# A change to a kernel

A Trainium2 kernel in raw Bass. Each change is traced through the code before it is run; then its result is given, and at the end why.

## The inputs

From the reference program:

~~~python
kernel_name = 'mk_decoder_postln_d1_seqx_r8_991e30'
~~~

The reference program's inputs, by name, type and shape:

~~~text
x: float32 [64, 128, 128]
ctx_768: float32 [64, 77, 96]
mask_BxS2_bf1: bool [64, 77]
L0_attn_W_qkv: float32 [128, 384]
L0_attn_b_qkv: float32 [384]
L0_attn_W_proj: float32 [128, 128]
L0_attn_b_proj: float32 [128]
L0_xattn_Wq: float32 [128, 128]
L0_xattn_Wk: float32 [96, 128]
L0_xattn_Wv: float32 [96, 128]
L0_xattn_Wo: float32 [128, 128]
L0_ffn_phi_w: float32 [2048, 128]
L0_ffn_phi_b: float32 [2048]
L0_ffn_expert_w: float32 [64, 128, 128]
L0_ffn_expert_b: float32 [64, 128]
~~~

## The kernel

This version passes the check below. Parts that the changes do not touch are left out, as marked.

~~~python
from contextlib import ExitStack
import numpy as np
import concourse.bass as bass
from concourse import mybir
ALU = mybir.AluOpType
ACT = mybir.ActivationFunctionType
X = mybir.AxisListType.X
F32 = mybir.dt.float32
F32R = mybir.dt.float32r
F16 = mybir.dt.float16
BF16 = mybir.dt.bfloat16
U8 = mybir.dt.uint8
B, S, D = 64, 128, 128
TOKENS = B * S
J, JP, CD = 77, 78, 96
HEADS, HD = 16, 8
SCALE = float(HD) ** -0.5
EXPERTS, SLOTS = 64, 32
NP = EXPERTS * SLOTS
MADE = SLOTS // 2
EPS = 1e-5
# ... lines 22 to 33 stand in the diff
    def __init__(self, i, c):
        self.known = isinstance(i, int)
        self.par = c % 2
        self.half = i + c // 2
        self.n = i * 2 + c
    def __sub__(self, s):
        return Item(self.half, self.par - s)
    def __add__(self, s):
        return Item(self.half, self.par + s)
    def within(self, n):
        return not self.known or 0 <= self.n < n
    def after(self, per, c):
        return self.n * per + c
    def turn(self, per, c):
        return self.half * per + c
def steps(eng, n, lag, step, ahead=0, unroll=4):
    lo = (lag + 3) // 2
    hi = lo + (n - ahead - 2 * lo) // unroll * (unroll // 2)
    for k in range(2 * lo):
        step(Item(k // 2, k % 2))
    with eng.Fori(0, (hi - lo) // (unroll // 2)) as i:
        for c in range(unroll):
            step(Item(i * (unroll // 2) + lo, c))
    for k in range(2 * hi, n + lag):
        step(Item(k // 2, k % 2))
def reach(eng, sem, value):
    if not isinstance(value, int) or value > 0:
        eng.wait_ge(sem, value)
class Store:
    def __init__(self, nc, ctx, stage):
        self.nc, self.ctx, self.stage = nc, ctx, stage
    def sb(self, name, shape, dt=F32):
        return self.ctx.enter_context(self.nc.sbuf_tensor(f"{self.stage}_{name}", shape, dt))
    def ps(self, name, shape, dt=F32):
        return self.ctx.enter_context(self.nc.psum_tensor(f"{self.stage}_{name}", shape, dt))
    def sem(self, name):
        return self.ctx.enter_context(self.nc.semaphore(f"{self.stage}_{name}"))
def setup(nc, io, w):
    with ExitStack() as ctx:
        st = Store(nc, ctx, "setup")
# ... lines 74 to 76 left out
        bproj = st.sb("bproj", [1, 128])
        brep = st.sb("brep", [128, 2, 128])
        ones = st.sb("ones", [128, 128])
# ... lines 80 to 87 stand in the diff
        cross_loads = [(w.xq, io["xq"]), (w.xk, io["xk"]), (w.xv, io["xv"]), (w.xo, io["xo"])]
        @block.sync
# ... lines 90 to 99 stand in the diff
                act.dma_start(dst[:], src).then_inc(cross_loaded, 16)
            act.wait_ge(rep, 1)
            act.activation(warm[:], ones[:, 0:1], ACT.Exp)
# ... lines 103 to 112 stand in the diff
                dve.tensor_scalar(brep[:, n, :], ones[:], bqkv[:, c:c + 1], None, ALU.mult).then_inc(rep, 1)
            dve.tensor_copy(w.ident16[:], w.ident)
            dve.tensor_scalar(w.neg_ident[:], w.ident, -1.0, None, ALU.mult)
            dve.wait_ge(cross_loaded, 16 * len(cross_loads))
            dve.tensor_scalar(w.xqs[:], w.xq[:], SCALE, None, ALU.mult)
            dve.wait_ge(folded, 1)
# ... lines 119 to 123 left out
            dve.tensor_copy(w.b2[:], pb[:, 128:256]).then_inc(evac, 1)
        @block.tensor
        def _(pe):
# ... lines 127 to 135 left out
def attention(nc, io, w):
    GB = 4
    GROUPS = B // GB
    x_in = io["x"].rearrange("(q b s) d -> q s b d", q=4, s=S)
    with ExitStack() as ctx:
        st = Store(nc, ctx, "attn")
# ... lines 142 to 148 left out
        mx = st.sb("mx", [128, GB])
        nb = [st.sb(f"nb{i}", [128, GB]) for i in range(2)]
        pr = [st.sb(f"pr{i}", [128, 512]) for i in range(2)]
        sums = [st.sb(f"sums{i}", [128, GB]) for i in range(2)]
        pT = [st.sb(f"pT{i}", [128, 512]) for i in range(2)]
        rinv = st.sb("rinv", [128, GB])
        y = [st.sb(f"y{i}", [128, GB, 128]) for i in range(2)]
        stats = st.sb("stats", [128, GB, 6])
        mv = [st.sb(f"mv{i}", [128, GB, 2]) for i in range(2)]
        veps = st.sb("veps", [128, GB])
        rstd = [st.sb(f"rstd{i}", [128, GB]) for i in range(2)]
        shift = [st.sb(f"shift{i}", [128, GB]) for i in range(2)]
        psU, psS, psT, psX = (st.ps(n, [128, 512]) for n in ("U", "S", "T", "X"))
        psO = [st.ps(f"O{i}", [128, 512]) for i in range(2)]
        psV = st.ps("V", [128, 2, 512])
        V = psV[:, :, 0:258].rearrange("p i (b e) -> p i b e", b=2)
        xT_loaded = [st.sem("xT_loaded0"), st.sem("xT_loaded1")]
        x_loaded = [st.sem(f"x_loaded{q}") for q in range(4)]
        (u_made, v_made, s_made, uT_ready, v_ready, rb_ready, a_ready, f_ready, p_ready, pT_made, pT_ready,
         o_made, mv_ready, rstd_ready, shift_ready, x1_ready, x1T_made, x1T_kept, low_ready, band_done, f2_done,
         mx_done, y_chain, pool_chain) = (
            st.sem(n) for n in ("u_made", "v_made", "s_made", "uT_ready", "v_ready", "rb_ready", "a_ready",
# ... lines 171 to 176 stand in the diff
        def groups(k, lag):
            return [k - lag] if 0 <= k - lag < GROUPS else []
        STEPS = range(GROUPS + 5)
        @block.gpsimd
        def _(pool):
# ... lines 182 to 184 left out
            for k in STEPS:
                for g in groups(k, 1):
                    pool.wait_ge(band_done, 3 * g + 1)
                    pool.tensor_tensor(band[4][:], band[1][:], band[2][:], ALU.add).then_inc(low_ready, 1)
                for g in groups(k, 3):
                    pool.wait_ge(mv_ready, g + 1)
                    pool.tensor_tensor(veps[:], mv[g % 2][:, :, 1], w.eps[:, 0:GB], ALU.add).then_inc(pool_chain, 1)
                    pool.wait_ge(pool_chain, g + 1)
                    reach(pool, x1_ready, g - 1)
                    pool.tensor_tensor(rstd[g % 2][:], veps[:], w.neg_half[:, 0:GB], ALU.pow).then_inc(rstd_ready, 1)
        @block.sync
        def _(sync):
# ... lines 197 to 202 stand in the diff
                for g in groups(k, 0):
                    pe.wait_ge(xT_loaded[g % 2], 16 * (g // 2 + 1))
                    reach(pe, uT_ready, g)
# ... lines 206 to 211 left out
                    ins.then_inc(v_made, 1)
# ... lines 213 to 242 left out
        def _(act):
            for k in STEPS:
# ... lines 245 to 269 left out
                for g in groups(k, 1):
# ... lines 271 to 273 left out
                    for b in range(GB):
                        c = slice(b * 128, (b + 1) * 128)
                        ins = act.activation(pr[g % 2][:, c], f2[g % 2][:, c], ACT.Exp, bias=nb[g % 2][:, b:b + 1],
                                             scale=0.5, accum_out=sums[g % 2][:, b:b + 1])
# ... lines 278 to 288 stand in the diff
                    reach(dve, f_ready, g)
                    av = a[g % 2][:]
                    dve.tensor_scalar(band[0][:], av, T_095, 2.0, ALU.is_gt, ALU.add)
                    dve.tensor_scalar(band[1][:], av, T_025, -1.4, ALU.is_lt, ALU.mult)
                    dve.tensor_scalar(band[2][:], av, T_01, -0.4, ALU.is_lt, ALU.mult).then_inc(band_done, 1)
                for g in groups(k, 0):
                    dve.wait_ge(v_made, g + 1)
                    reach(dve, a_ready, g)
                    dve.tensor_scalar(rb[:].rearrange("p (i b) -> p i b", i=2), V[:, :, :, 128], w.beta[:], SCALE,
                                      ALU.add, ALU.mult).then_inc(rb_ready, 1)
# ... lines 299 to 326 left out
                for g in groups(k, 1):
# ... lines 328 to 335 left out
                    dve.tensor_tensor(f2[g % 2][:], band[5][:], av, ALU.mult).then_inc(f2_done, 1)
# ... lines 337 to 339 left out
                for g in groups(k, 3):
                    dve.wait_ge(rstd_ready, g + 1)
                    reach(dve, x1_ready, g - 1)
                    dve.scalar_tensor_tensor(out=shift[g % 2][:], in0=mv[g % 2][:, :, 0], scalar=-1.0,
                                             in1=rstd[g % 2][:], op0=ALU.mult, op1=ALU.mult).then_inc(shift_ready, 1)
                for g in groups(k, 1):
                    dve.wait_ge(mx_done, g + 1)
                    dve.tensor_scalar(nb[g % 2][:], mx[:], -0.5, None, ALU.mult).then_inc(f_ready, 1)
# ... lines 348 to 368 stand in the diff
        stats = st.sb("stats", [128, 6])
        mv = [st.sb(f"mv{i}", [128, 2]) for i in range(2)]
# ... lines 371 to 654 stand in the diff
        diff = st.sb("diff", [128, 16, 128])
        psW = st.ps("W", [128, NP])
        diff_done, w_made, wh_done = (st.sem(n) for n in ("diff_done", "w_made", "wh_done"))
# ... lines 658 to 663 left out
        def _(dve):
# ... lines 665 to 676 left out
        def _(pe):
# ... lines 678 to 683 left out
        def _(act):
# ... lines 685 to 689 left out
def gather_slots(nc, io, w, psX):
    TILES = TOKENS // 128
    UNITS = 2 * TILES
    KEEPS = 3
    with ExitStack() as ctx:
        st = Store(nc, ctx, "gather")
        mx = [st.sb(f"mx{i}", [128, 2, 16], F32R) for i in range(2)]
# ... lines 697 to 711 left out
        stored = [st.sem(f"stored{i}") for i in range(KEEPS)]
# ... lines 713 to 719 left out
        def _(sync):
# ... lines 721 to 728 left out
        def _(pe):
# ... lines 730 to 758 left out
        def _(act):
# ... lines 760 to 784 left out
        def _(dve):
# ... lines 786 to 825 left out
        st = Store(nc, ctx, "expert")
        xt = st.sb("xt", [128, 4, 512])
        stats = st.sb("stats", [128, 16, 6])
        mv = st.sb("mv", [128, 16, 2])
        veps = st.sb("veps", [128, 16])
        rstd = st.sb("rstd", [128, 16])
# ... lines 832 to 836 left out
        psT = st.ps("T", [128, 16, 128])
# ... lines 838 to 848 left out
            def statistics(c):
                dve.wait_ge(t_made, c + 1)
                for k in PARTS[c]:
                    ins = dve.bn_stats(stats[:, k, :], psT[:, k, :])
                ins.then_inc(st_done, 1)
                dve.wait_ge(st_done, c + 1)
                dve.memset(w.scratch[:], 0.0)
                for k in PARTS[c]:
                    ins = dve.bn_aggr(mv[:, k, :], stats[:, k, :])
                ins.then_inc(mv_ready, 1)
            def normalise(c):
                dve.wait_ge(rstd_ready, c + 1)
                for k in PARTS[c]:
                    ins = dve.tensor_scalar(n[:, k, :], psT[:, k, :], mv[:, k, 0:1], rstd[:, k:k + 1],
                                            ALU.subtract, ALU.mult)
                ins.then_inc(n_ready, 1)
# ... lines 865 to 940 left out
def mix_slots(nc, w, out):
    TILES = TOKENS // 128
    UNITS = 2 * TILES
    READS = 3
    with ExitStack() as ctx:
        st = Store(nc, ctx, "mix")
        read = [st.sb(f"read{i}", [128, 2, 16, 32]) for i in range(READS)]
        high = [st.sb(f"high{i}", [128, 16]) for i in range(2)]
        less = [st.sb(f"less{i}", [128, 2, 16, 32]) for i in range(2)]
        mx = [st.sb(f"mx{i}", [128, 16], F32R) for i in range(2)]
        e = [st.sb(f"e{i}", [128, 16, EXPERTS]) for i in range(2)]
        sums = [st.sb(f"sums{i}", [128, 16]) for i in range(2)]
# ... lines 953 to 956 left out
        stats = st.sb("stats", [128, 6])
        mv = [st.sb(f"mv{i}", [128, 2]) for i in range(2)]
        veps = st.sb("veps", [128, 1])
        rstd = [st.sb(f"rstd{i}", [128, 1]) for i in range(2)]
        shift = [st.sb(f"shift{i}", [128, 1]) for i in range(2)]
        res = [st.sb(f"res{i}", [128, 2, 128]) for i in range(2)]
        psL = [st.ps(f"L{i}", [128, 2, 512]) for i in range(2)]
        psT = st.ps("T", [128, 8, 128])
# ... lines 965 to 969 left out
        y_done, st_done, mv_ready, ve_done, rstd_ready, shift_ready, res_ready = (
            st.sem(n) for n in ("y_done", "st_done", "mv_ready", "ve_done", "rstd_ready", "shift_ready", "res_ready"))
        loaded = [st.sem(f"loaded{i}") for i in range(READS)]
        stored = [st.sem("stored0"), st.sem("stored1")]
# ... lines 974 to 997 left out
        def _(pe):
            for k in ORDER:
                for t in tiles(k, 0):
                    at = slice(t * 128, t * 128 + 128)
# ... lines 1002 to 1030 left out
        def _(act):
# ... lines 1032 to 1052 left out
        def _(dve):
            def invert_sums(u):
                dve.wait_ge(e_ready, u + 1)
                dve.tensor_reduce(sums[u % 2][:], e[u % 2][:], X, ALU.add).then_inc(sum_done, 1)
                dve.wait_ge(sum_done, u + 1)
                reach(dve, c_ready, u - 1)
                dve.reciprocal(rinv[u % 2][:], sums[u % 2][:]).then_inc(rinv_ready, 1)
# ... lines 1060 to 1085 left out
        def _(pool):
            def divide(u):
                pool.wait_ge(rinv_ready, u + 1)
                reach(pool, cT_made, u - 1)
                pool.tensor_tensor(cc[u % 2][:], e[u % 2][:],
                                   rinv[u % 2][:].unsqueeze(2).to_broadcast([128, 16, EXPERTS]), ALU.mult)\
                    .then_inc(c_ready, 1)
            for k in ORDER:
# ... lines 1094 to 1102 left out
                for t in tiles(k, 7):
# ... lines 1104 to 1107 left out
                    pool.tensor_tensor(rstd[t % 2][:], veps[:], w.neg_half[:, 0:1], ALU.pow).then_inc(rstd_ready, 1)
                    pool.wait_ge(rstd_ready, t + 1)
# ... lines 1110 to 1113 left out
def decoder_block(nc, io, out):
    with ExitStack() as ctx:
        st = Store(nc, ctx, "kept")
        w = Weights()
        w.xres = st.sb("xres", [128, TOKENS])
# ... lines 1119 to 1133 stand in the diff
        with ExitStack() as first:
            sf = Store(nc, first, "first")
            w.x1T = sf.sb("x1T", [128, TOKENS])
            w.m, w.w2a, w.b2 = sf.sb("m", [128, 128]), sf.sb("w2a", [128, 129]), sf.sb("b2", [128, 128])
# ... lines 1138 to 1147 stand in the diff
        w.yk = w.phi
        w.kept = nc.dram_tensor("kept_logits", (TOKENS, 2, SLOTS - MADE, 32), F32, kind="Internal").ap()
# ... lines 1150 to 1162 left out
def kernel(**inputs):
    import concourse.bacc as bacc
    from concourse.bass_utils import run_bass_kernel_spmd
    get = lambda name: np.asarray(inputs[name])
# ... lines 1167 to 1177 stand in the diff
    }
    nc = bacc.Bacc("TRN2", target_bir_lowering=False, num_devices=1)
    arrays, io = {}, {}
    for name, a in host.items():
        a = np.ascontiguousarray(a)
        arrays[f"in_{name}"] = a
        io[name] = nc.dram_tensor(f"in_{name}", a.shape, mybir.dt.from_np(a.dtype), kind="ExternalInput").ap()
# ... lines 1185 to 1188 left out
~~~

## The check

Each version is built for the chip and then run in the instruction-level simulator with its race detector on. The run must end, and the outputs must be finite and agree with the reference within bounds. A version can fail by a data race, a semaphore race, a deadlock, NaN or inf, wrong values, a read of memory that it has not written, or a refusal by the build. The simulator fills memory that was never written with NaN and refuses most reads of bytes that still belong to an earlier tile. The race detector takes semaphore waits and drains, with what follows from them, as order. Queue order serves between TensorE's matmuls and transposes, except in the row-tile case below; on another engine it does not order a compute instruction's write after an earlier compute instruction's read, whatever the distance. It also counts as data races, when nothing orders them, two engines on one PSUM bank and 32-partition quadrant, reads included; two matmuls from different row tiles of one tiling mode into one bank and quadrant; and two Pool instructions in which different Q7 cores both read or both write the same 16 partitions, the cores being counted from each operand's start partition. A wait on an engine's compute instruction covers its earlier compute instructions. Most reads of SBUF or PSUM bytes last written under another tensor's name are refused, padding included.

## Change 1, to the kernel above

~~~diff
--- before.py
+++ after.py
@@ -22,12 +22,12 @@
 FILL = float(np.uint32(0x7F7F0000).view(np.float32))
 T_01, T_025, T_085, T_095 = (float(np.float32(np.log(p / (1 - p)))) for p in (0.1, 0.25, 0.85, 0.95))
 ROWS = range(0, 128, 32)
-C_IDENT, C_HEAD, C_SEL, C_END = 0, 128, 132, 136
+C_IDENT, C_ROW, C_SEL, C_END = 0, 128, 129, 133
 def constants():
     k = np.arange(128)
     c = np.zeros((128, C_END), np.float32)
-    c[:, C_IDENT:C_HEAD] = np.eye(128)
-    c[:, C_HEAD:C_SEL] = (k[:, None] % 32) // HD == np.arange(4)[None, :]
+    c[:, C_IDENT:C_ROW] = np.eye(128)
+    c[:, C_ROW] = k % 32 == 3
     c[:, C_SEL:C_END] = k[:, None] % 32 == np.arange(4)[None, :]
     return c
 class Item:
@@ -80,8 +80,8 @@
         warm = st.sb("warm", [128, 1])
         pa = st.ps("pa", [128, 512])
         pb = st.ps("pb", [128, 512])
-        loaded, cross_loaded, mask_clear, rep, folded, evac = (
-            st.sem(n) for n in ("loaded", "cross_loaded", "mask_clear", "rep", "folded", "evac"))
+        loaded, cross_loaded, rep, folded, evac = (
+            st.sem(n) for n in ("loaded", "cross_loaded", "rep", "folded", "evac"))
         block = ctx.enter_context(nc.Block())
         loads = [(wT, io["w_qkvT"].rearrange("(c e) d -> e c d", c=3)), (wproj, io["w_proj"]), (bqkv, io["b_qkv"]),
                  (bproj, io["b_proj"]), (w.consts, io["consts"])]
@@ -90,10 +90,7 @@
         def _(sync):
             for dst, src in loads:
                 sync.dma_start(dst[:], src).then_inc(loaded, 16)
-            sync.wait_ge(mask_clear, 1)
-            for p in ROWS:
-                sync.dma_start(w.mask[p:p + 1, :], io["mask"]).then_inc(w.mask_loaded, 16)
-            sync.dma_start(w.maskT[:], io["maskT"]).then_inc(w.mask_loaded, 16)
+            sync.dma_start(w.mask[:], io["mask"]).then_inc(w.mask_loaded, 16)
         @block.scalar
         def _(act):
             for dst, src in cross_loads:
@@ -103,10 +100,8 @@
         @block.vector
         def _(dve):
             dve.memset(ones[:], 1.0).then_inc(rep, 1)
-            dve.memset(w.mask[:].bitcast(mybir.dt.uint32), 0).then_inc(mask_clear, 1)
             dve.memset(w.neg_half[:], -0.5)
             dve.memset(w.eps[:], EPS)
-            dve.memset(w.ones16[:], 1.0)
             dve.wait_ge(loaded, 16 * len(loads))
             dve.wait_ge(rep, 1)
             for n, c in enumerate((0, 2)):
@@ -171,6 +166,7 @@
                                 "f_ready", "p_ready", "pT_made", "pT_ready", "o_made", "mv_ready",
                                 "rstd_ready", "shift_ready", "x1_ready", "x1T_made", "x1T_kept", "low_ready",
                                 "band_done", "f2_done", "mx_done", "y_chain", "pool_chain"))
+        fill_made = st.sem("fill_made")
         block = ctx.enter_context(nc.Block())
         def residual(g):
             return slice(g * 512, (g + 1) * 512)
@@ -197,6 +193,9 @@
             for g in range(GROUPS):
                 reach(sync, s_made, g - 1)
                 sync.dma_start(xTg[g % 2][:], io["xT"][:, residual(g)]).then_inc(xT_loaded[g % 2], 16)
+                if g == 1:
+                    sync.wait_ge(fill_made, 1)
+                    sync.dma_start(w.fill_by_batch, w.fills[:]).then_inc(w.fill_stored, 16)
         @block.tensor
         def _(pe):
             for k in STEPS:
@@ -278,11 +277,9 @@
                     ins.then_inc(p_ready, 1)
         @block.vector
         def _(dve):
-            dve.wait_ge(w.mask_loaded, 16 * (len(ROWS) + 1))
-            dve.tensor_scalar(w.fillT[:], w.maskT[:], 1.0, FILL, ALU.subtract, ALU.mult)
-            dve.memset(w.fill[:].rearrange("a (b t) -> a b t", t=JP)[:, :, J], -FILL)
-            dve.tensor_scalar(w.fill[:].rearrange("a (b t) -> a b t", t=JP)[:, :, 0:J],
-                              w.mask[:].rearrange("a (b t) -> a b t", t=J), 1.0, FILL, ALU.subtract, ALU.mult)
+            dve.wait_ge(w.mask_loaded, 16)
+            dve.memset(w.fills[:, J:JP], -FILL)
+            dve.tensor_scalar(w.fills[:, 0:J], w.mask[:], 1.0, FILL, ALU.subtract, ALU.mult).then_inc(fill_made, 1)
             for k in STEPS:
                 for g in groups(k, 1):
                     dve.wait_ge(a_ready, g + 1)
@@ -348,21 +345,18 @@
 def attend_context(nc, io, w):
     PAIRS = B // 2
     HW = 4 * JP
+    WIDE = 256 + 2 * JP
     with ExitStack() as ctx:
         st = Store(nc, ctx, "cross")
         cg = [st.sb(f"cg{i}", [CD, 2 * JP]) for i in range(2)]
-        qkh = [st.sb(f"qkh{i}", [128, 256 + 2 * JP], F32R) for i in range(2)]
-        qkl = [st.sb(f"qkl{i}", [128, 256 + 2 * JP], F32R) for i in range(2)]
-        fp = [st.sb(f"fp{i}", [128, 2, JP], BF16) for i in range(2)]
-        fb = [st.sb(f"fb{i}", [J, 2]) for i in range(2)]
-        kbh = [st.sb(f"kbh{i}", [128, 2, 4, JP], F32R) for i in range(2)]
-        kbl = [st.sb(f"kbl{i}", [128, 2, 4, JP], F32R) for i in range(2)]
-        vd = [st.sb(f"vd{i}", [128, 8, 160]) for i in range(2)]
+        qk = [st.sb(f"qk{i}", [128, 2, WIDE], F32R) for i in range(2)]
+        pack = [st.sb(f"pack{i}", [128, 4, WIDE], F32R) for i in range(2)]
+        vd = [st.sb(f"vd{i}", [128, 8, 160]) for i in range(3)]
         od = st.sb("od", [128, 160])
         mx = [st.sb(f"mx{i}", [128, 128], F32R) for i in range(2)]
         pick = st.sb("pick", [128, 4, JP], F32R)
         mT = st.sb("mT", [128, 128], F32R)
-        pT = st.sb("pT", [128, 4, 4, 128])
+        pT = [st.sb(f"pT{i}", [128, 4, 4, 128]) for i in range(2)]
         rs = st.sb("rs", [128, 128])
         oT = [st.sb(f"oT{i}", [128, 128]) for i in range(2)]
         y = [st.sb(f"y{i}", [128, 128]) for i in range(2)]
@@ -371,284 +365,280 @@
         veps = st.sb("veps", [128, 1])
         rstd = [st.sb(f"rstd{i}", [128, 1]) for i in range(2)]
         xp = [st.sb(f"xp{i}", [128, 128]) for i in range(2)]
+        halves = nc.dram_tensor("cross_halves", (2, 2, 128, WIDE), F32, kind="Internal").ap()
         psS = st.ps("S", [128, 2, 512])
         psP = st.ps("P", [J, 4, 4, 128])
         psO = st.ps("O", [128, 2, 128])
         psM = st.ps("M", [128, 512])
-        QUERY, KEY, BOTH = slice(0, 256), slice(256, 256 + 2 * JP), slice(0, 256 + 2 * JP)
+        QUERY, KEY = slice(0, 256), slice(256, WIDE)
         c_loaded = [st.sem("c_loaded0"), st.sem("c_loaded1")]
-        qk_made, qkh_ready, qkl_ready, kbh_ready, kbl_ready, v_made, vd_ready, fp_ready, fb_ready = (
-            st.sem(n) for n in ("qk_made", "qkh_ready", "qkl_ready", "kbh_ready", "kbl_ready", "v_made", "vd_ready",
-                                "fp_ready", "fb_ready"))
+        stored = [st.sem("stored0"), st.sem("stored1")]
+        packed = [st.sem("packed0"), st.sem("packed1")]
+        qk_made, high_ready, low_ready, v_made, vd_ready = (
+            st.sem(n) for n in ("qk_made", "high_ready", "low_ready", "v_made", "vd_ready"))
         s_made, mx_ready, m_made, mT_ready, t_made, e_ready, av_made, rs_ready, oT_ready = (
             st.sem(n) for n in ("s_made", "mx_ready", "m_made", "mT_ready", "t_made", "e_ready", "av_made", "rs_ready",
                                 "oT_ready"))
-        pj_made, y_done, st_done, mv_ready, ve_done, rstd_ready, x2_ready, xT_made, xh_ready, xl_ready = (
+        pj_made, y_done, st_done, mv_ready, ve_done, rstd_ready, x2_ready, x2_kept, xT_made, xh_ready, xl_ready = (
             st.sem(n) for n in ("pj_made", "y_done", "st_done", "mv_ready", "ve_done", "rstd_ready", "x2_ready",
-                                "xT_made", "xh_ready", "xl_ready"))
-        consts_set = st.sem("consts_set")
+                                "x2_kept", "xT_made", "xh_ready", "xl_ready"))
+        pack_set, consts_set, od_set = st.sem("pack_set"), st.sem("consts_set"), st.sem("od_set")
         block = ctx.enter_context(nc.Block())
-        def earlier(r, b, s):
-            return r + (b - s) // 2, (b - s) % 2
+        PACKS = 6 * 16
+        STEPS = range(-2, B + 3)
+        def is_batch(n):
+            return 0 <= n < B
         def blocks(t):
             return t.rearrange("j c (h e) -> j c h e", e=40)[:, :, :, 0:8]
+        def tokens(n):
+            return slice(n * 128, n * 128 + 128)
         @block.sync
         def _(sync):
             sync.dma_start(w.phi[:], io["phi"].rearrange("(c r) d -> r c d", r=128)).then_inc(w.phi_loaded, 16)
             sync.dma_start(w.bias[:], io["phi_b"]).then_inc(w.phi_loaded, 16)
-            def step(r):
-                if r.within(PAIRS):
-                    reach(sync, v_made, r.after(1, -1))
-                    sync.dma_start(cg[r.par][:], io["ctxT"][:, bass.ds(r.n * 2 * JP, 2 * JP)])\
-                        .then_inc(c_loaded[r.par], 16)
-            steps(sync, PAIRS, 0, step)
+            def load_context(r):
+                reach(sync, v_made, r - 1)
+                sync.dma_start(cg[r % 2][:], io["ctxT"][:, r * 2 * JP:(r + 1) * 2 * JP]).then_inc(c_loaded[r % 2], 16)
+            load_context(0)
+            sync.wait_ge(pack_set, 2)
+            sync.wait_ge(w.fill_stored, 16)
+            for r in range(PAIRS):
+                if r + 1 < PAIRS:
+                    load_context(r + 1)
+                reach(sync, t_made, 2 * r - 2)
+                own = pack[r % 2][:].bitcast(F32)
+                fill = w.fill[r:r + 1].unsqueeze(1).to_broadcast([4, 4, 2 * JP])
+                sync.dma_start(own[3:128:32, :, KEY], fill).then_inc(packed[r % 2], 16)
+                sync.wait_ge(low_ready, r + 1)
+                sync.dma_start(halves[r % 2].rearrange("h p c -> p h c"), qk[r % 2][:].bitcast(F32))\
+                    .then_inc(stored[r % 2], 16)
+                sync.wait_ge(stored[r % 2], 16 * (r // 2 + 1))
+                high, low = (halves[r % 2, i].rearrange("(e q) c -> e q c", q=4) for i in range(2))
+                for j, cols, src in ((0, slice(0, WIDE), high), (1, QUERY, low), (1, KEY, high), (2, QUERY, high),
+                                     (2, KEY, low)):
+                    sync.dma_start(own[j:128:4, :, cols], src[:, :, cols]).then_inc(packed[r % 2], 16)
         @block.tensor
         def _(pe):
-            pe.wait_ge(consts_set, 1)
-            def queries_keys(r, _):
-                pe.wait_ge(c_loaded[r.par], r.turn(16, 16))
-                pe.matmul(psM[:, QUERY], w.xqs[:], w.x1T[:, bass.ds(r.n * 256, 256)], start=True, stop=True)
-                pe.matmul(psM[:, KEY], w.xk[:], cg[r.par][:], start=True, stop=True).then_inc(qk_made, 1)
-            def own_values(r, _):
+            held = []
+            def take_bank(reader, count):
+                for sem, value in held:
+                    pe.wait_ge(sem, value)
+                held[:] = [(reader, count)]
+            def queries_keys(r):
+                take_bank(low_ready, r + 1)
+                pe.wait_ge(c_loaded[r % 2], 16 * (r // 2 + 1))
+                pe.matmul(psM[:, QUERY], w.xqs[:], w.x1T[:, r * 256:(r + 1) * 256], start=True, stop=True)
+                pe.matmul(psM[:, KEY], w.xk[:], cg[r % 2][:], start=True, stop=True).then_inc(qk_made, 1)
+            def own_values(r):
+                take_bank(vd_ready, r + 1)
                 for b in range(2):
-                    ins = pe.matmul(psM[0:J, b * 128:(b + 1) * 128], cg[r.par][:, b * JP:b * JP + J], w.xv[:],
+                    ins = pe.matmul(psM[0:J, b * 128:(b + 1) * 128], cg[r % 2][:, b * JP:b * JP + J], w.xv[:],
                                     start=True, stop=True)
                 ins.then_inc(v_made, 1)
-            def turn_max(r, b):
-                pe.wait_ge(mx_ready, r.after(4, 2 * b + 2))
-                pe.matmul(psM[:, 0:128], mx[b][:], w.neg_ident[:], start=True, stop=True).then_inc(m_made, 1)
-            def project(r, b):
-                pe.wait_ge(oT_ready, r.after(2, b + 1))
-                pe.matmul(psM[:, 0:128], oT[b][:], w.xo[:], start=True, stop=True).then_inc(pj_made, 1)
-            def turn_x2(r, b):
-                pe.wait_ge(x2_ready, r.after(2, b + 1))
-                pe.transpose(psM[:, 0:128], xp[b][:], w.ident).then_inc(xT_made, 1)
-            USES = [(project, y_done, 2, 0), (queries_keys, qkl_ready, 0, None), (turn_max, mT_ready, 1, 0),
-                    (turn_x2, xl_ready, 2, 0), (project, y_done, 2, 1), (own_values, vd_ready, 0, None),
-                    (turn_max, mT_ready, 1, 1), (turn_x2, xl_ready, 2, 1)]
-            def use_bank(k, n):
-                make, _, lag, b = USES[n]
-                if not (k - lag).within(PAIRS):
-                    return
-                for back in range(1, 17):
-                    m = n - back
-                    _, read, lag_m, b_m = USES[m % 8]
-                    r = k - lag_m + m // 8
-                    if r.within(PAIRS):
-                        pe.wait_ge(read, r.after(1, 1) if b_m is None else r.after(2, b_m + 1))
-                        break
-                make(k - lag, b)
-            def scores(r, b, half):
-                if b == 0 and half == 0:
-                    pe.wait_ge(fp_ready, r.after(1, 1))
-                    pe.wait_ge(kbh_ready, r.after(1, 1))
-                    pe.wait_ge(kbl_ready, r.after(1, 1))
-                reach(pe, mx_ready, r.after(4, 2 * b + half))
-                bc = slice(b * 128, b * 128 + 128)
-                for i in range(2):
-                    g = 32 * (2 * half + i)
-                    gr = slice(g, g + 32)
-                    out = psS[:, i, 0:HW]
-                    kh_, kl_ = kbh[r.par][gr, b, :, :], kbl[r.par][gr, b, :, :]
-                    pe.matmul(out, qkh[r.par][gr, bc], kh_, start=True, stop=False)
-                    pe.matmul(out, qkl[r.par][gr, bc], kh_, start=False, stop=False)
-                    pe.matmul(out, qkh[r.par][gr, bc], kl_, start=False, stop=False)
-                    fill = fp[r.par][g:g + 1, b, :].unsqueeze(1).to_broadcast([1, 4, JP])
-                    ins = pe.matmul(out, w.ones16[g:g + 1, :], fill, start=False, stop=True)
+            def turn_max(n):
+                pe.wait_ge(mx_ready, 2 * n + 2)
+                take_bank(mT_ready, n + 1)
+                pe.matmul(psM[:, 0:128], mx[n % 2][:], w.neg_ident[:], start=True, stop=True).then_inc(m_made, 1)
+            def project(n):
+                pe.wait_ge(oT_ready, n + 1)
+                take_bank(y_done, n + 1)
+                pe.matmul(psM[:, 0:128], oT[n % 2][:], w.xo[:], start=True, stop=True).then_inc(pj_made, 1)
+            def turn_x2(n):
+                pe.wait_ge(x2_ready, n + 1)
+                take_bank(xl_ready, n + 1)
+                pe.transpose(psM[:, 0:128], xp[n % 2][:], w.ident).then_inc(xT_made, 1)
+            def scores(n, half):
+                r, b = n // 2, n % 2
+                if n % 2 == 0 and half == 0:
+                    pe.wait_ge(packed[r % 2], PACKS * (r // 2 + 1))
+                reach(pe, mx_ready, 2 * n + half)
+                for q in range(4):
+                    for i in range(2):
+                        g = 32 * (2 * half + i)
+                        row = pack[r % 2][g:g + 32, q, :]
+                        ins = pe.matmul(psS[:, i, q * JP:(q + 1) * JP], row[:, b * 128:b * 128 + 128],
+                                        row[:, 256 + b * JP:256 + (b + 1) * JP], start=True, stop=True,
+                                        skip_group_check=True)
                 ins.then_inc(s_made, 1)
-            def turned_scores(r, b):
-                reach(pe, e_ready, r.after(4, 2 * b))
-                bc = slice(b * 128, b * 128 + 128)
-                for h in range(4):
-                    for n, (ks, qs) in enumerate(((kbh, qkh), (kbl, qkh), (kbh, qkl))):
-                        for g in range(4):
-                            gr = slice(32 * g, 32 * g + 32)
-                            pe.matmul(psP[:, g, h, :], ks[r.par][gr, b, h, 0:J], qs[r.par][gr, bc],
-                                      start=(h == 0 and n == 0), stop=False, skip_group_check=True)
-                pe.wait_ge(mT_ready, r.after(2, b + 1))
-                for h in range(4):
-                    for g in range(4):
-                        gr = slice(32 * g, 32 * g + 32)
-                        ins = pe.matmul(psP[:, g, h, :], pick[gr, h, 0:J], mT[gr, :], start=False, stop=True,
+            def turned_scores(n):
+                r, b = n // 2, n % 2
+                reach(pe, e_ready, n)
+                for q in range(4):
+                    for i in range(4):
+                        row = pack[r % 2][32 * i:32 * i + 32, q, :]
+                        pe.matmul(psP[:, i, q, :], row[:, 256 + b * JP:256 + b * JP + J], row[:, b * 128:b * 128 + 128],
+                                  start=(q == 0), stop=False, skip_group_check=True)
+            def shift(n):
+                pe.wait_ge(mT_ready, n + 1)
+                for q in range(4):
+                    for i in range(4):
+                        gr = slice(32 * i, 32 * i + 32)
+                        ins = pe.matmul(psP[:, i, q, :], pick[gr, q, 0:J], mT[gr, :], start=False, stop=True,
                                         skip_group_check=True)
                 ins.then_inc(t_made, 1)
-            def values(r, b):
-                if b == 0:
-                    pe.wait_ge(vd_ready, r.after(1, 1))
-                pe.wait_ge(e_ready, r.after(4, 2 * b + 2))
-                reach(pe, oT_ready, r.after(2, b))
-                for h in range(4):
-                    for g in range(4):
-                        pe.matmul(psO[32 * g:32 * g + 32, 0, :], vd[r.par][:, 4 * b + g, 32 * h:32 * h + 32],
-                                  pT[:, g, h, :], start=(h == 0), stop=(h == 3), skip_group_check=True)
-            def sums(r, b):
-                for h in range(4):
-                    for g in range(4):
-                        ins = pe.matmul(psO[32 * g:32 * g + 32, 1, :], od[:, 32 * h:32 * h + 32], pT[:, g, h, :],
-                                        start=(h == 0), stop=(h == 3), skip_group_check=True)
+            def values(n, part):
+                if part == 0:
+                    pe.wait_ge(vd_ready, n // 2 + 1)
+                    pe.wait_ge(e_ready, n + 1)
+                    reach(pe, oT_ready, n)
+                for i in range(2 * part, 2 * part + 2):
+                    for q in range(4):
+                        pe.matmul(psO[32 * q:32 * q + 32, 0, :], vd[n // 2 % 3][:, 4 * (n % 2) + q, 32 * i:32 * i + 32],
+                                  pT[n % 2][:, i, q, :], start=(i == 0), stop=(i == 3), skip_group_check=True)
+            def sums(n):
+                for i in range(4):
+                    for q in range(4):
+                        ins = pe.matmul(psO[32 * q:32 * q + 32, 1, :], od[:, 32 * i:32 * i + 32], pT[n % 2][:, i, q, :],
+                                        start=(i == 0), stop=(i == 3), skip_group_check=True)
                 ins.then_inc(av_made, 1)
-            def step(k):
-                r = k - 1
-                for b in range(2):
-                    r1, b1 = earlier(r, b, 1)
-                    if r.within(PAIRS):
-                        scores(r, b, 0)
-                    use_bank(k, 4 * b)
-                    if r.within(PAIRS):
-                        scores(r, b, 1)
-                    use_bank(k, 4 * b + 1)
-                    if r1.within(PAIRS):
-                        values(r1, b1)
-                    use_bank(k, 4 * b + 2)
-                    if r1.within(PAIRS):
-                        sums(r1, b1)
-                    use_bank(k, 4 * b + 3)
-                    if r.within(PAIRS):
-                        turned_scores(r, b)
-            for k in range(PAIRS + 2):
-                step(Item(k // 2, k % 2))
+            for n in STEPS:
+                if n == 0:
+                    pe.wait_ge(consts_set, 1)
+                if n == 2:
+                    pe.wait_ge(od_set, 4)
+                if is_batch(n):
+                    scores(n, 0)
+                if is_batch(n - 3):
+                    project(n - 3)
+                if is_batch(n - 2):
+                    values(n - 2, 0)
+                if is_batch(n):
+                    scores(n, 1)
+                if is_batch(n - 2):
+                    values(n - 2, 1)
+                if is_batch(n + 2):
+                    if n % 2 == 0:
+                        queries_keys(n // 2 + 1)
+                    else:
+                        own_values(n // 2 + 1)
+                if is_batch(n - 2):
+                    sums(n - 2)
+                if is_batch(n):
+                    turn_max(n)
+                    turned_scores(n)
+                if is_batch(n - 3):
+                    turn_x2(n - 3)
+                if is_batch(n):
+                    shift(n)
         @block.scalar
         def _(act):
-            act.wait_ge(consts_set, 1)
-            def exponentials(r, b):
-                act.wait_ge(t_made, r.after(2, b + 1))
-                if b == 0:
-                    act.wait_ge(fb_ready, r.after(1, 1))
-                reach(act, av_made, r.after(2, b))
+            def exponentials(n):
+                act.wait_ge(t_made, n + 1)
+                reach(act, av_made, n - 1)
                 for half in range(2):
                     hs = slice(2 * half, 2 * half + 2)
-                    act.activation(pT[0:J, hs, :, :], psP[:, hs, :, :], ACT.Exp, bias=fb[r.par][:, b:b + 1])\
-                        .then_inc(e_ready, 1)
-            def keep_max(r, b):
-                act.wait_ge(m_made, r.after(2, b + 1))
-                reach(act, t_made, r.after(2, b))
-                act.copy(mT[:], psM[:, 0:128]).then_inc(mT_ready, 1)
-            def keep_high(r, b):
-                act.wait_ge(xT_made, r.after(2, b + 1))
-                act.copy(w.xh[:, bass.ds(r.n * 256 + b * 128, 128)], psM[:, 0:128]).then_inc(xh_ready, 1)
-            def step(k):
-                r = k - 1
-                for b in range(2):
-                    r1, b1 = earlier(r, b, 1)
-                    if r1.within(PAIRS):
-                        exponentials(r1, b1)
-                    if b == 0 and k.within(PAIRS):
-                        act.wait_ge(qk_made, k.after(1, 1))
-                        reach(act, t_made, (k - 1).after(2, 0))
-                        act.copy(qkh[k.par][:], psM[:, BOTH]).then_inc(qkh_ready, 1)
-                    if b == 1 and k.within(PAIRS):
-                        act.wait_ge(v_made, k.after(1, 1))
-                        reach(act, av_made, (k - 1).after(2, 0))
-                        act.copy(blocks(vd[k.par][0:J]), psM[0:J, 0:256].rearrange("j (c h e) -> j c h e", c=8, h=4))\
+                    ins = act.activation(pT[n % 2][0:J, hs, :, :], psP[:, hs, :, :], ACT.Exp)
+                ins.then_inc(e_ready, 1)
+            for n in STEPS:
+                if n == 1:
+                    act.wait_ge(od_set, 4)
+                if is_batch(n - 1):
+                    exponentials(n - 1)
+                if is_batch(n + 2):
+                    r = n // 2 + 1
+                    if n % 2 == 0:
+                        act.wait_ge(qk_made, r + 1)
+                        reach(act, stored[r % 2], 16 * (r // 2))
+                        act.copy(qk[r % 2][:, 0, :], psM[:, 0:WIDE]).then_inc(high_ready, 1)
+                    else:
+                        act.wait_ge(v_made, r + 1)
+                        act.wait_ge(consts_set, 1)
+                        reach(act, av_made, 2 * r - 4)
+                        act.copy(blocks(vd[r % 3][0:J]), psM[0:J, 0:256].rearrange("j (c h e) -> j c h e", c=8, h=4))\
                             .then_inc(vd_ready, 1)
-                    if r.within(PAIRS):
-                        keep_max(r, b)
-                    if (k - 2).within(PAIRS):
-                        keep_high(k - 2, b)
-            steps(act, PAIRS, 2, step)
+                if is_batch(n):
+                    act.wait_ge(m_made, n + 1)
+                    reach(act, t_made, n)
+                    act.copy(mT[:], psM[:, 0:128]).then_inc(mT_ready, 1)
+                if is_batch(n - 3):
+                    act.wait_ge(xT_made, n - 2)
+                    act.copy(w.xh[:, tokens(n - 3)], psM[:, 0:128]).then_inc(xh_ready, 1)
         @block.vector
         def _(dve):
             for i in range(2):
+                dve.tensor_copy(pack[i][:, :, QUERY], w.fill_row.unsqueeze(2).to_broadcast([128, 4, 256]))
+                dve.memset(pack[i][:, :, KEY].bitcast(F32), 0.0).then_inc(pack_set, 1)
+            for i in range(2):
                 dve.memset(xp[i][:, 127:128], 1.0)
                 dve.memset(mx[i][:].bitcast(F32), 0.0)
+            for i in range(3):
                 dve.memset(vd[i][:], 0.0)
-            dve.memset(pT[64:128], 0.0)
-            dve.memset(od[:], 0.0).then_inc(consts_set, 1)
-            dve.wait_ge(consts_set, 1)
-            dve.memset(blocks(od[0:J].unsqueeze(1)), 1.0)
             dve.tensor_copy(pick[:], w.sel.unsqueeze(2).to_broadcast([128, 4, JP])).then_inc(consts_set, 1)
-            def peak(r, b, half):
-                dve.wait_ge(s_made, r.after(4, 2 * b + half + 1))
+            def split_low(r):
+                dve.wait_ge(high_ready, r + 1)
+                dve.tensor_tensor(qk[r % 2][:, 1, :], psM[:, 0:WIDE], qk[r % 2][:, 0, :], ALU.subtract)\
+                    .then_inc(low_ready, 1)
+            def peak(n, half):
+                dve.wait_ge(s_made, 2 * n + half + 1)
                 if half == 0:
-                    reach(dve, m_made, (r - 1).after(2, b + 1))
-                dve.tensor_reduce(mx[b][:].rearrange("t (g i) -> t g i", i=32)[:, 2 * half:2 * half + 2, 0:4],
+                    reach(dve, m_made, n - 1)
+                dve.tensor_reduce(mx[n % 2][:].rearrange("t (g i) -> t g i", i=32)[:, 2 * half:2 * half + 2, 0:4],
                                   psS[:, :, 0:HW].rearrange("p i (h t) -> p i h t", h=4), X, ALU.max)\
                     .then_inc(mx_ready, 1)
-            def invert_sums(r, b):
-                dve.wait_ge(av_made, r.after(2, b + 1))
-                reach(dve, oT_ready, r.after(2, b))
+            def add_residual(n):
+                dve.wait_ge(pj_made, n + 1)
+                reach(dve, x2_kept, n - 1)
+                dve.tensor_tensor(y[n % 2][:], psM[:, 0:128], w.xres[:, tokens(n)], ALU.add).then_inc(y_done, 1)
+                dve.wait_ge(y_done, n + 1)
+                dve.bn_stats(stats[:], y[n % 2][:]).then_inc(st_done, 1)
+            def aggregate(n):
+                dve.wait_ge(st_done, n + 1)
+                dve.memset(w.scratch[:], 0.0)
+                dve.bn_aggr(mv[n % 2][:], stats[:]).then_inc(mv_ready, 1)
+            def normalise(n):
+                dve.wait_ge(rstd_ready, n + 1)
+                reach(dve, xT_made, n - 1)
+                dve.tensor_scalar(xp[n % 2][:, 0:127], y[n % 2][:, 0:127], mv[n % 2][:, 0:1], rstd[n % 2][:],
+                                  ALU.subtract, ALU.mult).then_inc(x2_ready, 1)
+            def invert_sums(n):
+                dve.wait_ge(av_made, n + 1)
+                reach(dve, oT_ready, n)
                 dve.reciprocal(rs[:], psO[:, 1, :]).then_inc(rs_ready, 1)
-            def divide(r, b):
-                dve.wait_ge(rs_ready, r.after(2, b + 1))
-                reach(dve, pj_made, (r - 1).after(2, b + 1))
-                dve.tensor_tensor(oT[b][:], psO[:, 0, :], rs[:], ALU.mult).then_inc(oT_ready, 1)
-            def add_residual(r, b):
-                dve.wait_ge(pj_made, r.after(2, b + 1))
-                dve.tensor_tensor(y[b][:], psM[:, 0:128], w.xres[:, bass.ds(r.n * 256 + b * 128, 128)], ALU.add)\
-                    .then_inc(y_done, 1)
-            def statistics(r, b):
-                dve.wait_ge(y_done, r.after(2, b + 1))
-                dve.bn_stats(stats[:], y[b][:]).then_inc(st_done, 1)
-            def aggregate(r, b):
-                dve.wait_ge(st_done, r.after(2, b + 1))
-                dve.memset(w.scratch[:], 0.0)
-                dve.bn_aggr(mv[b][:], stats[:]).then_inc(mv_ready, 1)
-            def normalise(r, b):
-                dve.wait_ge(rstd_ready, r.after(2, b + 1))
-                reach(dve, xT_made, (r - 1).after(2, b + 1))
-                dve.tensor_scalar(xp[b][:, 0:127], y[b][:, 0:127], mv[b][:, 0:1], rstd[b][:],
-                                  ALU.subtract, ALU.mult).then_inc(x2_ready, 1)
-            def keep_residual(r, b):
-                dve.tensor_scalar(w.xres[:, bass.ds(r.n * 256 + b * 128, 128)], y[b][:], mv[b][:, 0:1], rstd[b][:],
-                                  ALU.subtract, ALU.mult)
-            def low_part(r, b):
-                at = bass.ds(r.n * 256 + b * 128, 128)
-                dve.wait_ge(xh_ready, r.after(2, b + 1))
-                dve.tensor_tensor(w.xl[:, at], psM[:, 0:128], w.xh[:, at], ALU.subtract).then_inc(xl_ready, 1)
-            def step(k):
-                r = k - 1
-                for b in range(2):
-                    r1, b1 = earlier(r, b, 1)
-                    if r.within(PAIRS):
-                        peak(r, b, 0)
-                    if (k - 2).within(PAIRS):
-                        add_residual(k - 2, b)
-                        statistics(k - 2, b)
-                    if r.within(PAIRS):
-                        peak(r, b, 1)
-                    if (k - 2).within(PAIRS):
-                        aggregate(k - 2, b)
-                    if b == 0 and k.within(PAIRS):
-                        dve.wait_ge(qkh_ready, k.after(1, 1))
-                        dve.tensor_tensor(qkl[k.par][:], psM[:, BOTH], qkh[k.par][:], ALU.subtract).then_inc(qkl_ready, 1)
-                    if (k - 2).within(PAIRS):
-                        normalise(k - 2, b)
-                        keep_residual(k - 2, b)
-                    if r1.within(PAIRS):
-                        invert_sums(r1, b1)
-                        divide(r1, b1)
-                    if (k - 2).within(PAIRS):
-                        low_part(k - 2, b)
-            steps(dve, PAIRS, 2, step)
+            def low_part(n):
+                dve.wait_ge(xh_ready, n + 1)
+                dve.tensor_tensor(w.xl[:, tokens(n)], psM[:, 0:128], w.xh[:, tokens(n)], ALU.subtract)\
+                    .then_inc(xl_ready, 1)
+            def divide(n):
+                dve.wait_ge(rs_ready, n + 1)
+                reach(dve, pj_made, n - 1)
+                dve.tensor_tensor(oT[n % 2][:], psO[:, 0, :], rs[:], ALU.mult).then_inc(oT_ready, 1)
+            for n in STEPS:
+                if is_batch(n):
+                    peak(n, 0)
+                if is_batch(n - 3):
+                    add_residual(n - 3)
+                if is_batch(n):
+                    peak(n, 1)
+                if is_batch(n - 3):
+                    aggregate(n - 3)
+                if is_batch(n + 2) and n % 2 == 0:
+                    split_low(n // 2 + 1)
+                if is_batch(n - 3):
+                    normalise(n - 3)
+                if is_batch(n - 2):
+                    invert_sums(n - 2)
+                if is_batch(n - 3):
+                    low_part(n - 3)
+                if is_batch(n - 2):
+                    divide(n - 2)
         @block.gpsimd
         def _(pool):
-            def keep_own(dst, src, r):
-                keys = src[r.par][:, KEY].rearrange("p (b t) -> p b t", b=2).unsqueeze(2).to_broadcast([128, 2, 4, JP])
-                own = w.head.unsqueeze(1).unsqueeze(3).to_broadcast([128, 2, 4, JP])
-                return pool.tensor_tensor(dst[r.par][:], keys, own, ALU.mult)
-            def inverse_deviation(r, b):
-                pool.wait_ge(mv_ready, r.after(2, b + 1))
-                pool.tensor_tensor(veps[:], mv[b][:, 1:2], w.eps[:, 0:1], ALU.add).then_inc(ve_done, 1)
-                pool.wait_ge(ve_done, r.after(2, b + 1))
-                pool.tensor_tensor(rstd[b][:], veps[:], w.neg_half[:, 0:1], ALU.pow).then_inc(rstd_ready, 1)
-            def step(k):
-                for b in range(2):
-                    if b == 0 and k.within(PAIRS):
-                        reach(pool, s_made, (k - 1).after(4, 0))
-                        pool.tensor_copy(fp[k.par][:], w.fill[:, bass.ds(k.n * 2 * JP, 2 * JP)]
-                                         .rearrange("p (b t) -> p b t", b=2)).then_inc(fp_ready, 1)
-                    if b == 1 and k.within(PAIRS):
-                        reach(pool, e_ready, (k - 1).after(4, 0))
-                        pool.tensor_copy(fb[k.par][:], w.fillT[:, bass.ds(k.n * 2, 2)]).then_inc(fb_ready, 1)
-                    if (k - 2).within(PAIRS):
-                        inverse_deviation(k - 2, b)
-                    if b == 0 and k.within(PAIRS):
-                        pool.wait_ge(qkh_ready, k.after(1, 1))
-                        reach(pool, t_made, (k - 1).after(2, 0))
-                        keep_own(kbh, qkh, k).then_inc(kbh_ready, 1)
-                        pool.wait_ge(qkl_ready, k.after(1, 1))
-                        keep_own(kbl, qkl, k).then_inc(kbl_ready, 1)
-            steps(pool, PAIRS, 2, step)
+            pool.memset(od[:], 0.0).then_inc(od_set, 1)
+            pool.wait_ge(od_set, 1)
+            pool.memset(blocks(od[0:J].unsqueeze(1)), 1.0).then_inc(od_set, 1)
+            for i in range(2):
+                pool.wait_ge(od_set, i + 2)
+                pool.memset(pT[i][64:128], 0.0).then_inc(od_set, 1)
+            pool.wait_ge(od_set, 4)
+            for n in range(B):
+                pool.wait_ge(mv_ready, n + 1)
+                pool.tensor_tensor(veps[:], mv[n % 2][:, 1:2], w.eps[:, 0:1], ALU.add).then_inc(ve_done, 1)
+                pool.wait_ge(ve_done, n + 1)
+                reach(pool, x2_kept, n - 1)
+                pool.tensor_tensor(rstd[n % 2][:], veps[:], w.neg_half[:, 0:1], ALU.pow).then_inc(rstd_ready, 1)
+                pool.wait_ge(rstd_ready, n + 1)
+                pool.tensor_scalar(w.xres[:, tokens(n)], y[n % 2][:], mv[n % 2][:, 0:1], rstd[n % 2][:],
+                                   ALU.subtract, ALU.mult).then_inc(x2_kept, 1)
 def prepare_slots(nc, w):
     with ExitStack() as ctx:
         st = Store(nc, ctx, "prep")
@@ -1119,15 +1109,15 @@
         w.xh = st.sb("xh", [128, TOKENS], F32R)
         w.xl = st.sb("xl", [128, TOKENS], F32R)
         w.consts = st.sb("consts", [128, C_END])
-        w.ident = w.consts[:, C_IDENT:C_HEAD]
-        w.head = w.consts[:, C_HEAD:C_SEL]
+        w.ident = w.consts[:, C_IDENT:C_ROW]
+        w.fill_row = w.consts[:, C_ROW:C_SEL]
         w.sel = w.consts[:, C_SEL:C_END]
         w.ident16 = st.sb("ident16", [128, 128], F16)
         w.neg_ident = st.sb("neg_ident", [128, 128], F32R)
         w.neg_half = st.sb("neg_half", [128, 16])
         w.eps = st.sb("eps", [128, 16])
         w.scratch = st.sb("scratch", [128, 1])
-        w.mask_loaded = st.sem("mask_loaded")
+        w.mask_loaded, w.fill_stored = st.sem("mask_loaded"), st.sem("fill_stored")
         w.phi_loaded, w.we_loaded, w.be_loaded = (st.sem(n) for n in ("phi_loaded", "we_loaded", "be_loaded"))
         w.phi = st.sb("phi", [128, 16, 128])
         w.bias = st.sb("bias", [128, 16])
@@ -1138,10 +1128,9 @@
             w.cvec, w.beta = sf.sb("cvec", [128, 1]), sf.sb("beta", [128, 1])
             w.xq, w.xqs, w.xo = sf.sb("xq", [128, 128]), sf.sb("xqs", [128, 128]), sf.sb("xo", [128, 128])
             w.xk, w.xv = sf.sb("xk", [CD, 128]), sf.sb("xv", [CD, 128])
-            w.mask = sf.sb("mask", [128, B * J], U8)
-            w.fill = sf.sb("fill", [128, B * JP], BF16)
-            w.maskT, w.fillT = sf.sb("maskT", [J, B], U8), sf.sb("fillT", [J, B])
-            w.ones16 = sf.sb("ones16", [128, 128], BF16)
+            w.mask, w.fills = sf.sb("mask", [B, J], U8), sf.sb("fills", [B, JP])
+            fill = nc.dram_tensor("kept_fill", (B, JP), F32, kind="Internal").ap()
+            w.fill_by_batch, w.fill = fill, fill.rearrange("(r b) t -> r (b t)", b=2)
             setup(nc, io, w)
             attention(nc, io, w)
             attend_context(nc, io, w)
@@ -1167,11 +1156,12 @@
     x = get("x").reshape(TOKENS, D)
     context = np.zeros((B, JP, CD), np.float32)
     context[:, :J] = get("ctx_768")
+    by_dim = np.arange(D).reshape(4, 32).T.reshape(D)
     host = {
-        "x": x, "xT": x.T, "ctxT": context.reshape(B * JP, CD).T, "mask": get("mask_BxS2_bf1").reshape(1, B * J), "maskT": get("mask_BxS2_bf1").T,
+        "x": x, "xT": x.T, "ctxT": context.reshape(B * JP, CD).T, "mask": get("mask_BxS2_bf1"),
         "w_qkvT": get("L0_attn_W_qkv").T, "b_qkv": get("L0_attn_b_qkv").reshape(3, D).T,
         "w_proj": get("L0_attn_W_proj"), "b_proj": get("L0_attn_b_proj").reshape(1, D),
-        "xq": get("L0_xattn_Wq"), "xk": get("L0_xattn_Wk"), "xv": get("L0_xattn_Wv"), "xo": get("L0_xattn_Wo"),
+        "xq": get("L0_xattn_Wq")[:, by_dim], "xk": get("L0_xattn_Wk")[:, by_dim], "xv": get("L0_xattn_Wv"), "xo": get("L0_xattn_Wo"),
         "phi": get("L0_ffn_phi_w"), "phi_b": get("L0_ffn_phi_b").reshape(16, 128).T,
         "expert_w": get("L0_ffn_expert_w"), "expert_bT": get("L0_ffn_expert_b").T,
         "consts": constants(),
~~~

### Trace

1. The hunks in order.
- Constants: `C_ROW` (`k % 32 == 3`) replaces `C_HEAD`; `C_END` becomes 133.
- setup semaphores: `mask_clear` goes.
- setup sync: one mask DMA, `mask_loaded` +16.
- setup DVE: the memsets of `mask` and `ones16` go.
- attention: new semaphore `fill_made`.
- attention sync: at g == 1, `fills` goes to DRAM, `fill_stored` +16.
- attention DVE: a memset of `fills[:, 77:78]` and a `tensor_scalar` into `fills[:, 0:77]`.
- attend_context: new `qk` [128,2,412], `pack` [128,4,412], 3 `vd`, 2 `pT`, DRAM `halves`; semaphores `stored`, `packed`, `pack_set`, `od_set`, `x2_kept`; all five engines rewritten over n = -2..66; `xres` now written on Pool.
- decoder_block: `fill_row`, `mask` [64,77], `fills` [64,78], `kept_fill`.
- host: `by_dim` permutes the columns of `xq` and `xk`.

2. Fill path. `fill_made` sits on the `tensor_scalar`, and a wait on it covers the earlier memset; the columns are disjoint. Sync waits `fill_made >= 1` before the store and `fill_stored >= 16` before the first read of `w.fill`. Closed by those two waits.

3. Layout of `pack`. `by_dim[4e+q] = 32q+e`, so `high[e, q]` holds dimension 32q+e. `own[j:128:4]` puts it on partition 4e+j, slot q. Row group i holds e = 8i..8i+7, that is head 4q+i. Per e the products are j=0 high·high, j=1 low·high, j=2 high·low. Partitions 4e+3 carry `fill_row` under QUERY: 1 on partitions 3, 35, 67, 99, where the fill DMA writes KEY, and 0 elsewhere, where KEY stays 0. `pick[gr, q]` selects row q of `mT`, the maximum of head 4q+i. In `values`, `vd[:, 4b+q, 32i:32i+32]` holds block h = i at 40i, offset 8i in the window, so output partition 32q+8i+e is the natural order for `xo`. The arithmetic agrees.

4. Count of `packed`. One fill DMA plus five gives 6 × 16 = 96 = `PACKS`. PE waits 96 at r = 0 and 1, 192 at r = 2, 1536 at r = 31. Can the DMAs of r = 2 help meet the wait of r = 0? They follow `reach(sync, t_made, 2)`, which comes after `scores(0, 0)`. The six DMAs write disjoint partitions and columns. The same `t_made >= 2r-2` covers PE's reads of pair r-2 (batches 2r-4 and 2r-3), and with them the earlier DMA reads of `halves[r % 2]`. ACT waits `stored >= 16*(r//2)` before rewriting `qk[r % 2]`; DVE follows through `high_ready`.

5. Semaphores `stored` and `c_loaded`. The next store on `stored[0]` (r = 2) needs `low_ready >= 3`, hence ACT's copy for r = 2, which comes after ACT's wait for 16. `load_context(r+1)` waits `v_made >= r`, which is `own_values(r-1)`, the last reader of that `cg` slot. At r = 0 sync loads context 1 with no wait; at r = 1 it needs `own_values(0)` from step -1, already reachable. No cycle: `low_ready >= r+1` comes from step 2r-2, and `scores(2r)` needs the pack two steps later.

6. Bank `psM`. PE order per step: project(n-3), queries_keys or own_values, turn_max(n), turn_x2(n-3). Each `take_bank` waits for the last reader of the use before. ACT reads in the same order, and DVE runs add_residual, split_low, low_part likewise. ACT and DVE on one use are ordered by `high_ready` and `xh_ready`. Step 5 as a test: project(2) waits `xl_ready >= 2`, low_part(1) of step 4, which needs only PE's step 4. turn_x2(2) waits normalise(2), ahead of low_part(2) on DVE. No deadlock there.

7. Row tiles. In `scores` the two row tiles write `psS[:, 0]` and `psS[:, 1]`, 2 KiB apart, so two banks. The next half reuses them from other row groups after `mx_ready >= 2n+half`, which follows `s_made`. `psP[:, i]` is 4·128·4 = 2048 bytes, one bank per row tile i, and `shift` uses the same row tile. `start=(q == 0)` clears the bits once per bank; later q overwrite and `shift` adds. PSUM is 2+4+1+1 = 8 banks.

8. Other reuses. `pT[n % 2]`: `av_made >= n-1` is sums(n-2). `psP`: `e_ready >= n`. `vd[r % 3]`: `av_made >= 2r-4` is batch 2r-5 of pair r-3. `psO`: `oT_ready >= n`. `y[n % 2]` and, through `y_done` and `st_done`, `mv[n % 2]`: `x2_kept >= n-1` is Pool's read of batch n-2. Pool's write of `xres` follows add_residual's read via `mv_ready`. `od_set` is a chain in which each increment follows a wait. `stats`: bn_stats(n+1) follows `x2_kept >= n`, which follows `mv_ready >= n+1`.

9. `rstd[n % 2]` is written on Pool and read by DVE in normalise and by Pool. Is Pool's write of `rstd[0]` for n = 2 ordered after normalise(0)? Pool waits `mv_ready >= 3`, from bn_aggr(2), later on DVE's queue than normalise(0), and a wait covers earlier instructions. Closed. `veps`: the write for n+1 follows `rstd_ready >= n+1`.

10. Initial DVE writes. The `pack` copy and memset are disjoint and covered by `pack_set >= 2`. `dve.memset(mx[i]...)` is followed by `peak(0, 0)`, a DVE write after `s_made >= 1`; PE waits `consts_set >= 1` at n == 0, so that chain orders it. `xp[:, 127:128]` is disjoint from normalise. `rs`: `oT_ready >= n` precedes the reciprocal.

11. Pool cores. In `pool.tensor_scalar(w.xres..., y, mv, rstd)` every operand starts at partition 0, all in SBUF. `pool.memset(pT[i][64:128])` starts at 64, so cores 0 to 3 counted from the start; it touches only `pT[i]`, and its neighbours are separated by `od_set` waits. ACT writes `pT[0:77]` after `od_set >= 4`. `od` rows 0:77 follow the wait for 1.

12. Operand legality. `own[j:128:4, :, cols]` steps partitions in dim 0, which the Trainium skill, "DMA: Bandwidth & Descriptors", names as the dim the partition comes from; its one-row-step rule is for compute engines. Both sides are F32 by `bitcast`, so no cast is asked of the sync queue. A broadcast source is allowed, the last dims are contiguous, and the store `h p c -> p h c` rearranges on the DRAM side. The fp32r matmul outputs of `scores` are 78 wide at offsets 78q, even; further fp32r rules the Trainium skill does not say. DVE's `split_low` has one PSUM input.

13. SBUF per partition in attend_context: qk 6592, pack 13184, vd 15360, pT 16384, about 51.5 KB, against the old 6592 + 9984 + 10240 + 8192 + 624, about 35.6 KB. Removed from `first`: mask 4928, fill 9984, ones16 256, fillT 256, maskT 64. Net growth is below 1 KB; the total is left open.

14. Weighing. No race, cycle or miscount appeared. The riskiest new access is the partition-strided DMA into `pack[r % 2]`, closed by `reach(sync, t_made, 2 * r - 2)` before it and the `PACKS` wait after it. What remains is the handling of those strided patterns and of fp32r operands written by DMA, which the printed lines do not decide. The forecast is a pass.

Verdict before the run: it passes the check (chance of passing: 62 in 100).

### Result

The version passed the check.

## Why change 1 passed

A near version failed with a data race:

~~~text
RaceCondition: Serialization hazard (Pool instruction with Q7 core 0 writing SBUF partitions 64-79 then Pool instruction with Q7 core 4 writing SBUF partitions 64-79): the earlier instruction is Pool instruction #59 and engine Pool is only synchronized with Pool instructions through #57 when the current instruction issues; two Q7 cores both reading, or both writing, the same 16 SBUF partitions at the same time can corrupt data and hang the Pool engine (seen on trn2 hardware). Make the Pool engine wait for the earlier instruction's completion before it issues the current one.
Earlier instruction:
[cut]
~~~

From that version to this one:

~~~diff
--- before.py
+++ after.py
@@ -496,5 +496,5 @@
                     pe.wait_ge(consts_set, 1)
                 if n == 2:
-                    pe.wait_ge(od_set, 2)
+                    pe.wait_ge(od_set, 4)
                 if is_batch(n):
                     scores(n, 0)
@@ -532,5 +532,5 @@
             for n in STEPS:
                 if n == 1:
-                    act.wait_ge(od_set, 1)
+                    act.wait_ge(od_set, 4)
                 if is_batch(n - 1):
                     exponentials(n - 1)
@@ -624,9 +624,11 @@
         @block.gpsimd
         def _(pool):
-            for i in range(2):
-                pool.memset(pT[i][64:128], 0.0)
             pool.memset(od[:], 0.0).then_inc(od_set, 1)
             pool.wait_ge(od_set, 1)
             pool.memset(blocks(od[0:J].unsqueeze(1)), 1.0).then_inc(od_set, 1)
+            for i in range(2):
+                pool.wait_ge(od_set, i + 2)
+                pool.memset(pT[i][64:128], 0.0).then_inc(od_set, 1)
+            pool.wait_ge(od_set, 4)
             for n in range(B):
                 pool.wait_ge(mv_ready, n + 1)
~~~

The tightest place was Pool's opening memsets, which the change moved there from DVE. The deciding rule comes from the check and the message: two Pool instructions may not have different Q7 cores write the same 16 partitions without a wait or an explicit drain, or what follows from them, to order the two, the cores being counted from each operand's start partition.

The near version issued `pool.memset(pT[i][64:128], 0.0)` twice and then `pool.memset(od[:], 0.0)` with no wait. Starting at partition 64, core 0 writes partitions 64-79; starting at 0, core 4 does. That matches the message, so #59 is likely the `pT[1]` memset and the later instruction the `od` memset. The tensors differ; the rule counts partitions, not bytes.

The same memsets stand in this version. `pool.wait_ge(od_set, i + 2)` holds the `pT[0]` memset until both `od` memsets are complete (value 2). `pool.wait_ge(od_set, 4)` holds the loop, whose write of `veps` starts at partition 0, until both `pT` memsets are complete.

The Trainium skill, "GPSIMD Engine Reference", states that consecutive Pool instructions are no barrier between cores. Either version on a chip: not run.

The trace in hindsight. Step 11 decided it: the `pT` memsets are "separated by `od_set` waits". Step 14 ranked the strided DMA riskier; the result settles that it and this kernel's DMA-written fp32r operands, those in `pack`, build and simulate correctly.

Step 8 is false twice. "`x2_kept >= n`, which follows `mv_ready >= n+1`": that count comes from Pool's batch n-1, after `mv_ready >= n`. `stats` is protected by `dve.wait_ge(y_done, n + 1)`, which covers the earlier `bn_aggr`. "each increment follows a wait": the first `od_set` increment has none.

Step 6, "needs only PE's step 4": `low_part(1)` waits `xh_ready >= 2`, ACT's copy; no cycle follows.

Step 13 left the SBUF total open; the build accepted it.

Step 1, "all five engines rewritten over n = -2..66", is false for two engines: sync loops over `range(PAIRS)` and Pool over `range(B)`; only PE, ACT and DVE run over `STEPS`. Step 3 calls row q of `mT` the maximum; `turn_max` multiplies by `w.neg_ident`, so it is the negated maximum, which `shift` then adds.

To carry over. When a change puts instructions on Pool whose operands start at different partitions, such as `[64:128]` beside `[:]`, work out the core that writes each 16 partitions from each start, and check for a completion wait between the neighbours on both sides, even where the tensors differ.
